# A change to a kernel

A Trainium2 kernel in raw Bass. Each change is traced through the code before it is run; then its result is given, and at the end why.

## The inputs

From the reference program:

~~~python
kernel_name = 'mk_decoder_preln_d2_seqx_r8_9e7971'
~~~

The reference program's inputs, by name, type and shape:

~~~text
x: float32 [4, 512, 128]
ctx_1024: float32 [4, 77, 128]
L0_attn_qkv_w: float32 [128, 384]
L0_attn_qkv_b: float32 [384]
L0_attn_qn_scale: float32 [8]
L0_attn_qn_bias: float32 [8]
L0_attn_kn_scale: float32 [8]
L0_attn_kn_bias: float32 [8]
L0_attn_ttt_gate: float32 [128, 512]
L0_attn_ttt_val: float32 [128, 512]
L0_attn_ttt_proj: float32 [512, 128]
L0_attn_proj_w: float32 [128, 128]
L0_attn_proj_b: float32 [128]
L0_xattn_Wq: float32 [128, 128]
L0_xattn_bq: float32 [128]
L0_xattn_Wk: float32 [128, 128]
L0_xattn_bk: float32 [128]
L0_xattn_Wv: float32 [128, 128]
L0_xattn_bv: float32 [128]
L0_xattn_Wo: float32 [128, 128]
L0_xattn_bo: float32 [128]
L0_ffn_w_up: float32 [512, 128]
L0_ffn_w_down: float32 [128, 512]
L1_attn_Wc: float32 [1280, 128]
L1_attn_bc: float32 [1280]
L1_attn_Wo: float32 [128, 1024]
L1_attn_bo: float32 [128]
L1_xattn_Wq: float32 [128, 512]
L1_xattn_Wkv: float32 [128, 1024]
L1_xattn_Wout: float32 [512, 128]
L1_xattn_gm: float32 [128]
L1_xattn_bm: float32 [128]
L1_xattn_gl: float32 [128]
L1_xattn_bl: float32 [128]
L1_ffn_Wq: float32 [16, 128, 8]
L1_ffn_Wk: float32 [16, 128, 8]
L1_ffn_Wv: float32 [16, 128, 8]
L1_ffn_gate_W: float32 [128, 8]
L1_ffn_W1: float32 [8, 128, 512]
L1_ffn_b1: float32 [8, 512]
L1_ffn_W2: float32 [8, 512, 128]
L1_ffn_b2: float32 [8, 128]
L1_ffn_ln1_g: float32 [128]
L1_ffn_ln1_b: float32 [128]
L1_ffn_ln2_g: float32 [128]
L1_ffn_ln2_b: float32 [128]
~~~

## The kernel

This version passes the check below. Parts that the changes do not touch are left out, as marked.

~~~python
import numpy as np
import concourse.bass as bass
from concourse import mybir
from contextlib import ExitStack
F32 = mybir.dt.float32
BF16 = mybir.dt.bfloat16
F32R = mybir.dt.float32r
U32 = mybir.dt.uint32
ALU = mybir.AluOpType
ACT = mybir.ActivationFunctionType
AX = mybir.AxisListType
BATCH, SEQ, D = 4, 512, 128
P = 128
QT = SEQ // P
TILES = BATCH * QT
CTX = 77
HEADS, HD = 16, 8
# ... lines 18 to 25 left out
XK = SEQ + CTX
# ... lines 27 to 30 left out
def decoder_kernel(nc, x, ctx_1024, qkv_w, qkv_b, qn_scale, qn_bias, kn_scale, kn_bias, ttt_gate, ttt_val,
# ... lines 32 to 35 left out
    with stack:
# ... lines 37 to 40 left out
        X = sb("X", [P, TILES, D])
        ident = sb("ident", [P, P])
        ident_bf = sb("ident_bf", [P, P], BF16)
        causal_bf = sb("causal_bf", [P, P], BF16)
        head_mask = sb("head_mask", [P, HEADS])
# ... lines 46 to 50 left out
        W0T = sb("W0T", [P, 3, D])
        WoA = sb("WoA", [P, GROUPS, D])
        SEL = sb("SEL", [P, GROUPS, D + HEADS])
# ... lines 54 to 60 left out
        WF = sb("WF", [P, 3, HEADS, HD])
# ... lines 62 to 65 left out
        NVEC = 44
        V = sb("V", [P, NVEC])
        vs = sb("vs", [P, 2])
        bc = sb("bc", [P, 7, D])
        BV0, BO0, BO1, G1, C1, G2, C2 = range(7)
        BROW = sb("BROW", [P, 1024], F32R)
        CT_all = sb("CT_all", [P, BATCH, CTX])
        CN_all = sb("CN_all", [P, BATCH, CTX])
# ... lines 74 to 79 left out
        KMA = sb("KMA", [P, 8 * XK])
        VA = sb("VA", [P, 4096])
        VPA = sb("VPA", [P, 2048])
        QXA = sb("QXA", [P, 2048])
        PB = sb("PB", [P, 2, XK])
        YN = sb("YN", [P, QT, D])
        Y2 = sb("Y2", [P, QT, D])
        YT = sb("YT", [P, SEQ])
        YF = sb("YF", [P, QT, D])
        CT = sb("CT", [P, CTX])
        CN = sb("CN", [P, CTX])
# ... lines 91 to 105 left out
        rsums = sb("rsums", [P, QT, HEADS])
# ... lines 107 to 162 left out
        PSUM = stack.enter_context(nc.psum_tensor("PSUM", [P, 8, 512], F32))
        def bank(i, n=512):
            return PSUM[:, i, 0:n]
# ... lines 166 to 169 left out
        class Norm:
            def __init__(self, name):
                self.var, self.rstd, self.done = sem(name + "_var"), sem(name + "_rstd"), sem(name + "_done")
        n_ctx, n_in, n_b = Norm("ctx_ln"), Norm("in_ln"), Norm("batch_ln")
        def ln_vector(dve, norm, n, srcs, dsts, rows=P):
            for j, s in enumerate(srcs):
                nc.vector.bn_stats(st[0:rows, j, :], s)
            dve.drain()
            for j in range(len(srcs)):
                nc.vector.bn_aggr(mv[0:rows, j, :], st[0:rows, j, :])
            dve.drain()
            k = len(srcs)
            nc.vector.tensor_scalar(var[0:rows, 0:k], mv[0:rows, 0:k, 1], LN_EPS, None, ALU.add).then_inc(norm.var, 1)
            dve.wait_ge(norm.rstd, n)
            for j, (s, d) in enumerate(zip(srcs, dsts)):
                last = nc.vector.tensor_scalar(d, s, mv[0:rows, j, 0:1], rstd[0:rows, j:j + 1],
                                               ALU.subtract, ALU.mult)
            last.then_inc(norm.done, 1)
        def ln_pool(pool, norm, n, rows=P, k=QT):
            pool.wait_ge(norm.var, n)
            nc.gpsimd.tensor_tensor(rstd[0:rows, 0:k], var[0:rows, 0:k], neg_half[0:rows, 0:k], ALU.pow)\
                .then_inc(norm.rstd, 1)
# ... lines 192 to 194 left out
        group([vrow[:, :]], V[:, :], NVEC, None)
        group([w0raw[:, i, :] for i in range(3)], W0T[:, :, :])
# ... lines 197 to 202 left out
        group([ctxraw[0:CTX, b, :] for b in range(BATCH)], CT_all[:, :, :], CTX)
        group([wo0pad[:, j, :, :] for j in range(4)], WoA[:, :, :], P, "pads")
        group([idpad[:, j, :, :] for j in range(4)], SEL[:, :, 0:D], P, "pads")
        group([ctxn[0:CTX, b, :] for b in range(BATCH)], CN_all[:, :, :], CTX, "ctx")
# ... lines 207 to 209 left out
        NLN = 8
        NTR = 6
        s_zero = sem("value_pads_zero")
        s_ctx = sem("context_row_ready")
        s_bT, s_bTs = sem("rows_transposed"), sem("rows_T_ready")
        s_pow, s_powd = sem("square_sums_ready"), sem("roots_ready")
        s_rowdone = sem("row_done")
# ... lines 217 to 265 left out
        def attention_vector(dve, b, a, maximum, normalise, copy_out):
# ... lines 267 to 270 left out
            done = 0
            for i in range(U + 1):
# ... lines 273 to 278 left out
                if i == a.group * (done + 1) + 4:
                    out_of(done)
                    done += 1
            for v in range(done, a.groups):
# ... lines 283 to 290 left out
        class Paired:
            def __init__(self, row, causal, opening):
                self.row, self.causal, self.opening = row, causal, opening.split()
            def stacks(self, b, s):
                return (2 * b + self.row) * PAIRS + s
# ... lines 296 to 310 left out
        def paired_tensor(pe, b, a, value, finish, project_values=None):
            T = nc.tensor
            def pick(i):
                keys, s0 = i % 2 == 0, 2 * (i // 2)
                pe.wait_ge(m_parts, 4 * (2 * b + a.row) + (2 if keys else 4))
# ... lines 316 to 340 left out
            def turn_maxima(s):
# ... lines 342 to 348 left out
                for t in range(QT):
                    last = T.matmul(PSUM[96:100, 7, t * P:(t + 1) * P],
                                    maxparts[:, s % 2, t, :, :].rearrange("p e w -> p (e w)").bitcast(F32), ident[:, :],
# ... lines 352 to 380 left out
            def spread(s):
                pe.wait_ge(m_inv, b * PAIRS + s + 1)
                for t in range(QT):
                    for e in range(2):
                        last = T.matmul(PSUM[e * VD:(e + 1) * VD, 7, t * P:(t + 1) * P],
                                        inv[:, 2 * t + e:2 * t + e + 1].to_broadcast([P, VD]), ident[:, :], start=True, stop=True)
                last.then_inc(m_spread, 1)
            def tiles(first, n):
                for i in range(first, min(first + n, 8 * PAIRS)):
                    scores(i // 8, i % 8)
            n = {"v": iter(range(8)), "p": iter(range(PAIRS)), "t": iter(range(12)), "x": iter(range(1))}
            for step in a.opening:
                {"v": project_values, "p": pick, "t": lambda i: tiles(i, 1), "x": turn_maxima}[step](next(n[step]))
            for s in range(PAIRS):
                ahead = 8 * s + 12
                scores_T(s, 0)
                tiles(ahead, 1)
                if s:
                    value(s - 1, 3)
                tiles(ahead + 1, 1)
# ... lines 401 to 403 left out
                tiles(ahead + 2, 2)
                value(s, 0)
                scores_T(s, 2)
                tiles(ahead + 4, 1)
# ... lines 408 to 410 left out
                tiles(ahead + 5, 1)
                scores_T(s, 3)
                tiles(ahead + 6, 1)
                value(s, 2)
                tiles(ahead + 7, 1)
# ... lines 416 to 428 left out
        def paired_scalar(act, b, a, values=None):
            A = nc.scalar
            def stack_rows(i):
# ... lines 432 to 434 left out
                if keys:
                    last = A.activation(KSTACK[:, s0:s0 + 2, :], PSUM[0:64, k:k + 2, :], ACT.Copy)
                else:
                    last = A.activation(QSTACK[:, s0:s0 + 2, :], PSUM[:, k:k + 2, :], ACT.Copy)
                last.then_inc(m_stacked, 1)
            def max_rows(s):
                act.wait_ge(m_turned, a.stacks(b, s + 1))
                A.activation(QSTACK[96:100, s, :], PSUM[96:100, 7, :], ACT.Copy).then_inc(m_rows, 1)
            def copy_out(s):
                if not a.causal or s % 2:
                    v = s // 2 if a.causal else s
                    act.wait_ge(m_values, a.groups(b, v + 1))
                    A.activation(OT[:, v, :], bank(6), ACT.Copy).then_inc(m_outs, 1)
            n = {"v": iter(range(8)), "p": iter(range(PAIRS)), "x": iter(range(1))}
            for step in a.opening:
                if step in n:
                    {"v": values, "p": stack_rows, "x": max_rows}[step](next(n[step]))
# ... lines 452 to 470 left out
        def paired_vector(dve, b, a, values=None):
            Vv = nc.vector
            def maxima(s, j):
                e, t = j // 4, j % 4
                dve.wait_ge(m_scores, 8 * a.stacks(b, s) + j + 1)
                Vv.tensor_reduce(negmax[:, s % 2, e, t:t + 1], bank(j % 2, a.width(t)), AX.X, ALU.max, negate=True)                    .then_inc(m_max, 1)
# ... lines 477 to 489 left out
            def tiles(first, n):
                for i in range(first, min(first + n, 8 * PAIRS)):
                    maxima(i // 8, i % 8)
                    if i % 8 == 7:
                        split_maxima(i // 8)
# ... lines 495 to 499 left out
            n = {"v": iter(range(8)), "t": iter(range(12))}
            for step in a.opening:
                if step in n:
                    {"v": values, "t": lambda i: tiles(i, 1)}[step](next(n[step]))
            for s in range(PAIRS):
                ahead = 8 * s + 12
                tiles(ahead, 2)
                if s and not a.causal:
                    add23(s - 1)
                tiles(ahead + 2, 1)
                if s >= 2 and not a.causal:
                    normalise(s - 2)
                tiles(ahead + 3, 1)
                tiles(ahead + 4, 4)
# ... lines 514 to 520 left out
        def paired_pool(pool, b, a):
            g = nc.gpsimd
            def keys(s):
                for e in range(2):
                    rows = slice(LANE * e, LANE * (e + 1))
                    g.tensor_tensor(KRING[rows, (2 * s + e) % 6, :], KSTACK[rows, s, :],
                                    ones_col[rows, 0:1].to_broadcast([LANE, SEQ]), ALU.mult).then_inc(m_keys, 1)
# ... lines 528 to 549 left out
        s_b_k, s_b_v, s_b_q, s_b_ks, s_b_vs, s_b_qs, s_b_km, s_b_o = (sem("x0_" + n) for n in (
# ... lines 551 to 562 left out
        VP = VPA[:, :].rearrange("p (t h c) -> p t h c", t=QT, h=HEADS)
        QS = QXA[:, 0:512]
        Qraw = QXA[:, 512:1024]
        Kraw = QXA[:, 1024:1536]
        KT0 = QXA[:, 1536:2048]
        KM0 = KMA[:, 0:HEADS * CTX].rearrange("p (h k) -> p h k", h=HEADS)
# ... lines 569 to 592 left out
        GM, BM, GL, BL, BQ0, BK0, BCQ, BCK = range(8)
        B1C = 8
        QSC, QBI, KSC, KBI = range(40, 44)
# ... lines 596 to 610 left out
        def _(sp):
            def load(dst, src, s):
                sp.dma_start(dst, src).then_inc(s, 16)
            load(X[:, :, :], x.rearrange("b (t p) d -> p (b t) d", p=P), s_x)
# ... lines 615 to 618 left out
            for i, w in enumerate((qn_scale, qn_bias, kn_scale, kn_bias)):
                load(vrow[40 + i:41 + i, :].rearrange("o (h d) -> o h d", d=HD),
                     w.rearrange("(o d) -> o d", o=1).unsqueeze(1).to_broadcast([1, HEADS, HD]), s_w0)
# ... lines 622 to 627 left out
            load(ctxraw[0:CTX, :, :], ctx_1024.rearrange("b s d -> s b d"), s_w0)
# ... lines 629 to 638 left out
            for i, w in enumerate((x0_bv, x0_bo, a1_bo, f1_g1, f1_c1, f1_g2, f1_c2)):
                load(bc[:, i, :], w.partition_broadcast(P), s_wr)
# ... lines 641 to 649 left out
            with sp.Fori(0, BATCH) as b:
                sp.wait_ge(s_rowdone, b + 1)
                sp.dma_start(out[bass.ds(b, 1), :, :].rearrange("o (t p) d -> p (o t) d", p=P),
                             X[:, bass.ds(b * QT, QT), :]).then_inc(s_out, 16)
            sp.wait_ge(s_out, 16 * BATCH)
        N_W0, N_WT, N_WR = 16 * 23, 16 * 8, 16 * 17
        @block.gpsimd
        def _(pool):
            g = nc.gpsimd
            g.memset(ident[:, :], 0.0)
            g.memset(ones[:, :], 1.0)
            g.memset(head_mask[:, :], 1.0)
# ... lines 662 to 668 left out
            g.memset(SEL[:, :, D:D + HEADS], 0.0)
# ... lines 670 to 677 left out
            g.affine_select(out=ident[:, :], in_=ident[:, :], compare_op=ALU.not_equal, fill=1.0, base=0,
                            pattern=[[-1, P]], channel_multiplier=1)
            g.affine_select(out=head_mask[:, :], in_=head_mask[:, :], compare_op=ALU.is_ge, fill=0.0, base=0,
                            pattern=[[-HD, HEADS]], channel_multiplier=1)
# ... lines 682 to 692 left out
            g.affine_select(out=SEL[:, :, D:D + HEADS], in_=SEL[:, :, D:D + HEADS], compare_op=ALU.not_equal, fill=1.0, base=-HD,
                            pattern=[[P, GROUPS], [-LANE, HEADS]], channel_multiplier=1)
# ... lines 695 to 700 left out
            for i in range(6):
                g.tensor_copy(KRING[:, i, :], row_mask[:, i % 2:i % 2 + 1].to_broadcast([P, SEQ]))
            pool.drain()
            g.affine_select(out=head_mask[:, :], in_=head_mask[:, :], compare_op=ALU.is_ge, fill=0.0, base=HD - 1,
                            pattern=[[HD, HEADS]], channel_multiplier=-1)
            g.tensor_copy(ident_bf[:, :], ident[:, :])
            g.tensor_scalar(idpad[:, :, :, 0:HD], ident[:, :].rearrange("p (j g c) -> p j g c", j=4, g=4),
# ... lines 708 to 710 left out
            g.tensor_copy(wo0pad[:, :, :, 0:HD], w0raw[:, 3, :].rearrange("p (j g c) -> p j g c", j=4, g=4))\
                .then_inc(s_pad, 1)
            ln_pool(pool, n_ctx, 1, CTX)
            with pool.Fori(0, BATCH) as c:
                ln_pool(pool, n_in, c + 1)
            with pool.Fori(0, STEPS) as step:
                for t in range(TILES):
                    n, par = step * TILES + t, t % 2
                    pool.wait_ge(s_t, n + 1)
                    g.tensor_tensor(zz, sg[par], t1[par], ALU.mult)
                    if t >= 2:
                        pool.wait_ge(s_dgu, n - 1)
                    g.tensor_tensor(ww[par], sg[par], t1[par], ALU.add)
                    pool.drain()
                    g.tensor_tensor(ww[par], ww[par], zz, ALU.subtract)
                    pool.drain()
                    pool.wait_ge(s_uc, n + 1)
# ... lines 728 to 740 stand in the diff
                    g.tensor_tensor(root[:, i, :], ssq[:, i, :], pos_half[:, 0:QT], ALU.pow).then_inc(s_powd, 1)
                norm()
                paired_pool(pool, b, full)
                norm()
                norm()
# ... lines 746 to 753 stand in the diff
            pe.wait_ge(s_const, 1)
            pe.wait_ge(s_w0, N_W0)
            pe.wait_ge(s_absum, 1)
            T.matmul(bank(7, 2), ones[:, :], sm[:, 0:2], start=True, stop=True).then_inc(s_thr, 1)
            for i, (srcs, dst, rows, after) in enumerate(prep):
                if after == "pads":
                    pe.wait_ge(s_pad, 1)
                if after == "ctx":
                    pe.wait_ge(n_ctx.done, 1)
                if after == "tern":
# ... lines 764 to 766 left out
                for j, s in enumerate(srcs):
                    last = T.transpose(PSUM[:, i % 7, j * rows:(j + 1) * rows], s, ident[0:rows, 0:rows])
# ... lines 769 to 771 left out
            with pe.Fori(0, BATCH) as c:
                pe.wait_ge(n_in.done, c + 1)
                for j in range(QT):
                    last = T.transpose(PSUM[:, 0, j * P:(j + 1) * P], YN[:, j, :], ident[:, :])
                last.then_inc(s_yT, 1)
                pe.wait_ge(s_yTs, c + 1)
                for j in range(QT):
                    T.matmul(PSUM[:, 1 + j, 0:384], YT[:, j * P:(j + 1) * P], wqkv, start=True, stop=True)\
                        .then_inc(s_qkv, 1)
                for w in range(2):
                    pe.wait_ge(s_qk, c + 1)
                    for j in range(QT):
                        last = T.transpose(PSUM[:, 5 + w, j * P:(j + 1) * P], qkvs[:, j, w, :], ident[:, :])
                    last.then_inc(s_qkT, 1)
            pe.wait_ge(s_qkTs, 2 * BATCH)
            pe.wait_ge(s_kn, BATCH)
            with pe.Fori(0, STEPS) as step:
# ... lines 789 to 796 left out
                for t in range(TILES):
                    n, par = step * TILES + t, t % 2
                    pe.wait_ge(s_h, n + 1)
                    for m in range(M):
                        last = T.transpose(PSUM[:, 2, m * P:(m + 1) * P], hh[par][:, m * P:(m + 1) * P], ident[:, :])
# ... lines 802 to 812 left out
                    T.transpose(PSUM[:, 3, 128:256], dp, ident[:, :]).then_inc(s_dpT, 1)
# ... lines 814 to 819 left out
                for i in range(3):
                    pe.wait_ge(s_x0, step * 3 + i + 1)
                    for m in range(M):
                        last = T.transpose(PSUM[:, 1 + i, m * P:(m + 1) * P], nx[i][:, m * P:(m + 1) * P], ident[:, :])
# ... lines 824 to 847 left out
            with pe.Fori(0, BATCH) as c:
                q = QTall[:, bass.ds(c * SEQ, SEQ)]
                for m in range(M):
                    n = c * M + m
                    if m >= 2:
                        pe.wait_ge(s_fh, n - 1)
                    T.matmul(bank(m % 2), gate[:, m * P:(m + 1) * P], q, start=True, stop=True).then_inc(s_fg, 1)
                    T.matmul(bank(2 + m % 2), val[:, m * P:(m + 1) * P], q, start=True, stop=True).then_inc(s_fu, 1)
                for m in range(M):
                    pe.wait_ge(s_fh, c * M + m + 1)
                    last = T.matmul(bank(4), proj[:, m, :], fh[:, m, :], start=(m == 0), stop=(m == M - 1))
                last.then_inc(s_fo, 1)
                pe.wait_ge(s_fos, c + 1)
                for j in range(QT):
# ... lines 862 to 878 stand in the diff
                        for k in range(n):
                            last = T.matmul(PSUM[:, dst, j * P:(j + 1) * P], OT[:, k, j * P:(j + 1) * P], weights[:, k, :],
                                            start=(k == 0), stop=(k == n - 1))
                    last.then_inc(s, 1)
                def turn4(k):
# ... lines 884 to 898 stand in the diff
                                    start=True, stop=True)
                def turn(k):
                    for g in range(GH):
                        last = T.transpose(PSUM[0:CTX, 2 + k % 2, g * P:(g + 1) * P], PB[:, k % 2, g * CTX:(g + 1) * CTX],
                                           ident[:, :])
                    return last
                def value(v):
                    for g in range(GH):
                        last = T.matmul(PSUM[g * LANE:(g + 1) * LANE, 4 + v % 2, :], VP[0:CTX, 0, 4 * v + g, :],
                                        PT0[0:CTX, v % 2, g, :], start=True, stop=True)
# ... lines 909 to 912 left out
                turn_rows(YN)
                for t in range(QT):
                    T.matmul(bank(t), YT[:, t * P:(t + 1) * P], upT[:, :], start=True, stop=True).then_inc(s_c_u, 1)
                for t in range(QT):
# ... lines 917 to 919 left out
                    for m in range(M):
                        last = T.transpose(PSUM[:, 4 + t % 2, m * P:(m + 1) * P], HC[:, t, m * P:(m + 1) * P], ident[:, :])
# ... lines 922 to 928 left out
                turn_rows(YN)
                T.matmul(bank(1), WcT[:, P:2 * P], YT[:, :], start=True, stop=True).then_inc(s_d_q, 1)
                T.matmul(bank(0), WcT[:, 0:P], YT[:, :], start=True, stop=True).then_inc(s_d_q, 1)
                def project_values(n):
                    if n >= 2:
                        pe.wait_ge(s_d_vs, b * 8 + n - 1)
                    T.matmul(bank(6 + n % 2), YT[:, (n // 2) * P:(n // 2 + 1) * P],
# ... lines 936 to 959 left out
                turn_rows(Y2, extra=1)
                for p in range(4):
                    T.matmul(bank(p), Wq1[:, p * P:(p + 1) * P], YT[:, :], start=True, stop=True).then_inc(s_e_q, 1)
                for p in range(4):
# ... lines 964 to 966 left out
                    T.matmul(bank(kb), Wkv1[:, p * P:(p + 1) * P], YT[:, :], start=True, stop=True)
                    T.matmul(bank(kb + 1, CTX), Wkv1[:, p * P:(p + 1) * P], CN[:, :], start=True, stop=True)\
                        .then_inc(s_e_k, 1)
                for c in range(5):
                    if c < 4:
                        pe.wait_ge(s_e_qs, b * 4 + c + 1)
                        T.matmul(bank(c), YT[:, c * P:(c + 1) * P], Wkv1[:, 512:1024], start=True, stop=True)\
                            .then_inc(s_e_v, 1)
                    else:
                        pe.wait_ge(s_e_ks, b * 4 + 3)
                        T.matmul(PSUM[0:CTX, 4, :], CN[:, :], Wkv1[:, 512:1024], start=True, stop=True)\
# ... lines 978 to 980 left out
                def score(i):
                    h, t, sb_ = i // 4, i % 4, 2 * (i % 2)
                    T.matmul(bank(sb_), QX[:, h // 2, t * P:(t + 1) * P], KM8[:, h, 0:SEQ], start=True, stop=True)
                    return T.matmul(bank(sb_ + 1, CTX), QX[:, h // 2, t * P:(t + 1) * P], KM8[:, h, SEQ:XK],
                                    start=True, stop=True)
                def turn(k):
                    for c in range(4):
                        T.transpose(PSUM[:, 4 + k % 2, c * P:(c + 1) * P], PB[:, k % 2, c * P:(c + 1) * P], ident[:, :])
                    if k >= 1:
                        pe.wait_ge(s_moved, ax.unit(b, k))
                    return T.transpose(PSUM[0:CTX, 7, 0:P], PB[:, k % 2, SEQ:XK], ident[:, :])
                def value(v):
                    for c in range(5):
                        rows = P if c < 4 else CTX
# ... lines 995 to 1002 left out
                turn_rows(YN)
                for i in (1, 0):
                    T.matmul(bank(i), WF[:, i, :, :].rearrange("p h d -> p (h d)"), YT[:, :], start=True, stop=True)\
                        .then_inc(s_f_q, 1)
                for c in range(QT):
                    last = T.matmul(PSUM[:, 6, c * P:(c + 1) * P], YT[:, c * P:(c + 1) * P],
                                    WF[:, 2, :, :].rearrange("p h d -> p (h d)"), start=True, stop=True)
                last.then_inc(s_f_v, 1)
                def value(s, c):
# ... lines 1012 to 1018 left out
                    for lane in range(4):
                        st_, h = s - 1 + lane // 2, 2 * (s - 1) + lane
                        last = T.matmul(PSUM[lane * LANE:(lane + 1) * LANE, 6, c * P:SEQ], VP[:, c, h, :],
# ... lines 1022 to 1024 left out
                def finish(first, n):
                    for g in range(first, first + n):
                        pe.wait_ge(m_outs, causal.groups(b, g + 1))
                        for j in range(QT):
                            last = T.matmul(bank(2 + j, D + HEADS), OT[:, g, j * P:(j + 1) * P], SEL[:, g, :],
# ... lines 1030 to 1034 left out
                turn_rows(YF, norm_done=False)
                for t in range(QT):
                    last = T.matmul(PSUM[:, 6, t * E:(t + 1) * E], YT[:, t * P:(t + 1) * P], gateW[:, :],
                                    start=True, stop=True)
                last.then_inc(s_f_g, 1)
                def up(e):
                    for m in range(M):
                        if e >= 1:
                            pe.wait_ge(s_f_hs, (b * E + e - 1) * M + m + 1)
                        T.matmul(bank(m), W1[:, e, m * P:(m + 1) * P], YT[:, :], start=True, stop=True).then_inc(s_f_h, 1)
# ... lines 1045 to 1055 left out
                pe.wait_ge(s_f_c, b + 1)
                for t in range(QT):
                    last = T.transpose(PSUM[0:E, 7, t * P:(t + 1) * P], comb[:, t, :], ident[:, :])
                last.then_inc(s_f_cT, 1)
                down(0)
                pe.wait_ge(s_f_cTs, b + 1)
                for t in range(QT):
                    last = T.matmul(PSUM[:, 6, t * P:(t + 1) * P], combT[:, t * P:(t + 1) * P], b2r[:, :],
                                    start=True, stop=True)
                last.then_inc(s_f_b2, 1)
# ... lines 1066 to 1073 stand in the diff
            for i, (srcs, dst, rows, after) in enumerate(prep):
                n = len(srcs) * rows
                act.wait_ge(s_tr, i + 1)
                if after == "ctx":
                    A.activation(dst, PSUM[:, i % 7, 0:n].rearrange("p (b s) -> p b s", b=BATCH), ACT.Identity,
                                 bias=V[:, BM:BM + 1], scale=V[:, GM:GM + 1]).then_inc(s_ev, 1)
                else:
                    A.activation(dst, PSUM[:, i % 7, 0:n].rearrange("p (b s) -> p b s", s=rows) if len(dst.shape) == 3
                                 else PSUM[:, i % 7, 0:n], ACT.Copy).then_inc(s_ev, 1)
                if i == 0:
                    act.wait_ge(s_ev, 1)
            A.activation(vs[:, 0:1], V[:, BQ0:BQ0 + 1], ACT.Copy, scale=HD ** -0.5)
            A.activation(vs[:, 1:2], V[:, BCQ:BCQ + 1], ACT.Copy, scale=HD ** -0.5)
            A.activation(aI, ident[:, :], ACT.Copy, scale=NS_A)
            with act.Fori(0, BATCH) as c:
                act.wait_ge(s_yT, c + 1)
                A.activation(YT[:, :], bank(0), ACT.Copy).then_inc(s_yTs, 1)
# ... lines 1091 to 1095 left out
                A.activation(QTall[:, bass.ds(c * SEQ, SEQ)], bank(5), ACT.Identity, scale=V[:, QSC:QSC + 1],
                             bias=V[:, QBI:QBI + 1]).then_inc(s_qkTs, 1)
                act.wait_ge(s_qkT, 2 * c + 2)
                A.activation(KTall[:, bass.ds(c * SEQ, SEQ)], bank(6), ACT.Identity, scale=V[:, KSC:KSC + 1],
                             bias=V[:, KBI:KBI + 1]).then_inc(s_qkTs, 1)
            with act.Fori(0, STEPS) as step:
                def gate_val(t):
# ... lines 1103 to 1107 left out
                    A.activation(us[par], bank(1), ACT.Copy).then_inc(s_uc, 1)
                gate_val(0)
                for t in range(TILES):
                    n = step * TILES + t
                    act.wait_ge(s_hT, n + 1)
                    A.activation(hTs, bank(2), ACT.Copy).then_inc(s_hTs, 1)
# ... lines 1114 to 1116 left out
                    A.activation(dpT, PSUM[:, 3, 128:256], ACT.Copy).then_inc(s_dpTs, 1)
# ... lines 1118 to 1121 left out
                for i in range(3):
                    act.wait_ge(s_xt0, step * 3 + i + 1)
                    A.activation(nxT[i], bank(1 + i), ACT.Copy).then_inc(s_xt0s, 1)
                with act.Fori(0, NS_ITERS) as it:
                    k = (step * NS_ITERS + it) * 3
                    for i in range(3):
                        act.wait_ge(s_A, k + i + 1)
                        A.activation(nA[i], PSUM[:, i, 0:P], ACT.Copy).then_inc(s_As, 1)
                    for i, bx in enumerate((3, 5, 7)):
                        act.wait_ge(s_XN, k + i + 1)
                        act.wait_ge(s_XTN, k + i + 1)
                        A.activation(nx[i], bank(bx), ACT.Copy).then_inc(s_XNs, 1)
            with act.Fori(0, BATCH) as c:
                for m in range(M):
                    n = c * M + m
                    act.wait_ge(s_fg, n + 1)
# ... lines 1138 to 1156 stand in the diff
                                            bias=nmax[:, i % 2, g:g + 1], accum_out=rsum[:, i % 2, g:g + 1])
                    return last
                def move(k):
                    j, t = k // 4, k % 4
                    return A.activation(PT0[0:CTX, j % 2, :, t * P:(t + 1) * P],
                                        PSUM[0:CTX, 2 + k % 2, :].rearrange("p (g q) -> p g q", g=4), ACT.Copy)
                attention_scalar(act, b, a0, exp, move)
                rows_T()
                act.wait_ge(s_c_r1, b + 1)
                for t in range(QT):
                    act.wait_ge(s_c_u, b * QT + t + 1)
                    A.activation(HC[:, t, :], bank(t), ACT.Gelu, scale=root[:, 0, t:t + 1]).then_inc(s_c_g, 1)
                for t in range(QT):
                    act.wait_ge(s_c_T, b * QT + t + 1)
                    A.activation(HTC[:, t, :], bank(4 + t % 2), ACT.Copy).then_inc(s_c_Ts, 1)
                def exp_at(base, width):
                    def exp(i):
                        w = width(i)
                        return A.activation(PB[:, i % 2, 0:w], PSF[:, base(i):base(i) + w], ACT.Exp, bias=nmax[:, i % 2, 0:1],
                                            accum_out=rsum[:, i % 2, 0:1])
                    return exp
                rows_T()
                act.wait_ge(s_d_q, 2 * b + 1)
                A.activation(Kraw, bank(1), ACT.Identity, bias=V[:, BCK:BCK + 1]).then_inc(s_d_qb, 1)
                act.wait_ge(s_d_q, 2 * b + 2)
                A.activation(Qraw, bank(0), ACT.Identity, scale=HD ** -0.5, bias=vs[:, 1:2]).then_inc(s_d_qb, 1)
                def values(n):
                    act.wait_ge(s_d_v, b * 8 + n + 1)
                    A.activation(V1[:, n // 2, 512 * (n % 2):512 * (n % 2 + 1)], bank(6 + n % 2), ACT.Copy, scale=SLOPE)\
                        .then_inc(s_d_vx, 1)
                paired_scalar(act, b, full, values)
                rows_T(V[:, GL:GL + 1], V[:, BL:BL + 1])
                for p in range(4):
                    act.wait_ge(s_e_q, b * 4 + p + 1)
                    A.activation(QX[:, p, :], bank(p), ACT.Copy, scale=XD ** 0.5).then_inc(s_e_qs, 1)
                for c in range(5):
                    rows = P if c < 4 else CTX
                    act.wait_ge(s_e_v, b * 5 + c + 1)
                    A.activation(VX[0:rows, c, :], PSUM[0:rows, c, :], ACT.Copy).then_inc(s_e_vs, 1)
                def move(k):
                    h, t = k // 4, k % 4
                    A.activation(PTe[0:CTX, h % 3, 4, t * P:(t + 1) * P], PSUM[0:CTX, 7, 0:P], ACT.Copy)
                    return A.activation(PTe[:, h % 3, 0:4, t * P:(t + 1) * P],
                                        bank(4 + k % 2).rearrange("p (c q) -> p c q", c=4), ACT.Copy)
                attention_scalar(act, b, ax, exp_at(lambda i: 1024 * (i % 2), lambda i: XK), move)
                rows_T()
                act.wait_ge(s_f_q, 2 * b + 1)
                A.activation(Kraw, bank(1), ACT.Copy).then_inc(s_f_qs, 1)
                act.wait_ge(s_f_q, 2 * b + 2)
                A.activation(Qraw, bank(0), ACT.Copy, scale=D ** -0.5).then_inc(s_f_qs, 1)
                paired_scalar(act, b, causal)
                rows_T()
                def relu(e):
                    if e >= 2:
                        act.wait_ge(s_f_dn, b * E + e - 1)
                    for m in range(M):
                        act.wait_ge(s_f_h, (b * E + e) * M + m + 1)
                        A.activation(HE[:, e % 2, m, :], bank(m), ACT.Relu, bias=V[:, B1C + e * M + m:B1C + e * M + m + 1])\
                            .then_inc(s_f_hs, 1)
                relu(0)
                act.wait_ge(s_f_d, b + 1)
                A.activation(tw[:, 1, :], tw[:, 0, :], ACT.Exp).then_inc(s_f_e, 1)
                relu(1)
                act.wait_ge(s_f_cT, b + 1)
# ... lines 1221 to 1227 stand in the diff
            def head_groups(ap):
                return ap.rearrange("p t w (h d) -> p (t w h) d", d=HD)
            dve.wait_ge(s_w0, N_W0)
            Vv.tensor_reduce(sm[:, 0:1], upraw, AX.X, ALU.add, apply_absolute_value=True)
            Vv.tensor_reduce(sm[:, 1:2], downraw, AX.X, ALU.add, apply_absolute_value=True).then_inc(s_absum, 1)
            dve.wait_ge(s_thr, 1)
            Vv.tensor_scalar(sm[:, 2:4], bank(7, 2), 0.5 / (HID * D), None, ALU.mult)
            dve.drain()
            Vv.tensor_scalar(sm[:, 4:6], sm[:, 2:4], -1.0, None, ALU.mult)
            dve.drain()
# ... lines 1238 to 1246 left out
            ln_vector(dve, n_ctx, 1, [ctxraw[0:CTX, b, :] for b in range(BATCH)],
                      [ctxn[0:CTX, b, :] for b in range(BATCH)], CTX)
# ... lines 1249 to 1253 left out
            Vv.tensor_scalar(biasraw[tail, :], biasraw[tail, :], ident[tail, 97:98], None, ALU.mult)
            dve.drain()
            Vv.scalar_tensor_tensor(BROW[tail, :], BROW[tail, :].bitcast(F32), ident[tail, 96:97], biasraw[tail, :],
# ... lines 1257 to 1260 left out
            for dst, src in ((kscale, kscale8), (kbias, kbias8)):
                Vv.tensor_copy(dst.rearrange("p (h d) -> p h d", d=HD), src.unsqueeze(1).to_broadcast([P, HEADS, HD]))
            with dve.Fori(0, BATCH) as c:
                ln_vector(dve, n_in, c + 1, [X[:, bass.ds(c * QT + j, 1), :].rearrange("p o d -> p (o d)") for j in range(QT)],
                          [YN[:, j, :] for j in range(QT)])
                for j in range(QT):
                    dve.wait_ge(s_qkv, c * QT + j + 1)
                    Vv.tensor_tensor(qkvs[:, j, :, :].rearrange("p w d -> p (w d)"), PSUM[:, 1 + j, 0:256], bqkv[:, 0:256], ALU.add)
                    last = Vv.tensor_tensor(Vn[:, bass.ds(c * QT + j, 1), :].rearrange("p o d -> p (o d)"), PSUM[:, 1 + j, 256:384],
# ... lines 1270 to 1272 left out
                Vv.tensor_reduce(normw[:, 0:128], sq4.rearrange("p (g d) -> p g d", d=HD), AX.X, ALU.add).then_inc(s_ss, 1)
# ... lines 1274 to 1278 left out
                g3 = VA[:, 0:1024].rearrange("p (g d) -> p g d", d=HD)
                Vv.tensor_tensor(g3, g3, normw[:, 0:128].unsqueeze(2).to_broadcast([P, P, HD]), ALU.mult).then_inc(s_qk, 1)
                dve.drain()
                Vv.tensor_tensor(kraw, qkvs[:, :, 1, :], kscale.unsqueeze(1).to_broadcast([P, QT, D]), ALU.mult)
                dve.drain()
                Vv.tensor_tensor(Kn[:, bass.ds(c * QT, QT), :], kraw, kbias.unsqueeze(1).to_broadcast([P, QT, D]), ALU.add)\
# ... lines 1285 to 1341 left out
            with dve.Fori(0, BATCH) as c:
# ... lines 1343 to 1347 left out
                    dve.wait_ge(s_fu, n + 1)
                    Vv.tensor_tensor(fh[:, m, :], bank(2 + m % 2), ft[:, m % 2, :], ALU.mult).then_inc(s_fh, 1)
                dve.wait_ge(s_fy, c + 1)
                xs = X[:, bass.ds(c * QT, QT), :]
                Vv.tensor_tensor(Y2[:, :, :], PSUM[:, 5, :].rearrange("p (t d) -> p t d", d=D),
                                 bproj.unsqueeze(1).to_broadcast([P, QT, D]), ALU.add)
                dve.drain()
                Vv.tensor_tensor(xs, xs, Y2[:, :, :], ALU.add).then_inc(s_fx, 1)
            Vv.memset(VPA[:, :], 0.0)
            dve.drain()
# ... lines 1358 to 1365 stand in the diff
                def tiles(y):
                    return [y[:, j, :] for j in range(QT)]
                def norm(src, dst):
                    dve.drain()
                    ln_vector(dve, n_b, b * NLN + next(lns), src, dst)
                def rows(i):
                    return bc[:, i, :].unsqueeze(1).to_broadcast([P, QT, D])
                def tok(n):
                    return bank(n).rearrange("p (t d) -> p t d", d=D)
                def split(i, raw):
                    Vv.tensor_copy(PARTS[:, 2 * i, :], raw).then_inc(m_parts, 1)
                    dve.drain()
                    Vv.tensor_tensor(PARTS[:, 2 * i + 1, :], raw, PARTS[:, 2 * i, :].bitcast(F32), ALU.subtract)\
                        .then_inc(m_parts, 1)
                def normaliser(width):
                    def normalise(k):
                        Vv.reciprocal(rinv[:, k % 2, 0:1], rsum[:, k % 2, 0:1])
                        dve.drain()
                        w = width(k)
                        return Vv.tensor_scalar(PB[:, k % 2, 0:w], PB[:, k % 2, 0:w], rinv[:, k % 2, 0:1], None, ALU.mult)
                    return normalise
                def maximum_of(base, width):
# ... lines 1388 to 1400 stand in the diff
                def normalise(k):
                    Vv.reciprocal(rinv[:, k % 2, :], rsum[:, k % 2, :])
                    dve.drain()
                    p3 = PB[:, k % 2, 0:4 * CTX].rearrange("p (g k) -> p g k", g=4)
                    return Vv.tensor_tensor(p3, p3, rinv[:, k % 2, :].unsqueeze(2).to_broadcast([P, 4, CTX]), ALU.mult)
                attention_vector(dve, b, a0, maximum, normalise, lambda v: Vv.tensor_copy(OT[:, v, :], bank(4 + v % 2)))
                dve.wait_ge(s_b_o, b + 1)
                Vv.tensor_tensor(Y2[:, :, :], tok(6), rows(BO0), ALU.add)
                dve.drain()
                Vv.tensor_tensor(xs, xs, Y2[:, :, :], ALU.add)
                norm([xt(j) for j in range(QT)], tiles(YN))
                dve.drain()
                for j in range(QT):
                    last = Vv.tensor_tensor_reduce(out=KMA[:, j * P:(j + 1) * P], in0=YN[:, j, :], in1=YN[:, j, :], scale=1.0,
# ... lines 1415 to 1420 left out
                for j in range(QT):
                    dve.wait_ge(s_c_g, b * QT + j + 1)
                    last = Vv.tensor_tensor_reduce(out=KMA[:, 512 * (j + 1):512 * (j + 2)], in0=HC[:, j, :], in1=HC[:, j, :],
                                                   scale=1.0, scalar=0.0, op0=ALU.mult, op1=ALU.add, accum_out=ssq[:, 1, j:j + 1])
# ... lines 1425 to 1431 left out
                for j in range(QT):
                    Vv.scalar_tensor_tensor(xt(j), PSUM[:, 6, j * P:(j + 1) * P], root[:, 1, j:j + 1], xt(j), ALU.mult, ALU.add)
                norm([xt(j) for j in range(QT)], tiles(YN))
# ... lines 1435 to 1444 left out
                Vv.tensor_tensor(xs, xs, YN[:, :, :], ALU.add)
# ... lines 1446 to 1451 left out
                norm([xt(j) for j in range(QT)], tiles(YN))
                norm(tiles(YN), tiles(Y2))
# ... lines 1454 to 1463 left out
                norm([xt(j) for j in range(QT)], tiles(YN))
# ... lines 1465 to 1468 left out
                Vv.tensor_copy(VP[:, :, :, 0:HD].rearrange("p t h d -> p (t h) d"),
                               bank(6).rearrange("p (g d) -> p g d", d=HD)).then_inc(s_f_vs, 1)
                paired_vector(dve, b, causal)
                dve.wait_ge(s_f_o, b + 1)
                Vv.reciprocal(rsums[:, :, :], PSUM[:, 2:6, D:D + HEADS])
                dve.drain()
                for j in range(QT):
                    Vv.tensor_tensor(Y2[:, j, :].rearrange("p (h d) -> p h d", d=HD), bank(2 + j, D).rearrange("p (h d) -> p h d", d=HD),
                                     rsums[:, j, :].unsqueeze(2).to_broadcast([P, HEADS, HD]), ALU.mult)
                norm(tiles(Y2), tiles(Y2))
# ... lines 1479 to 1483 left out
                Vv.tensor_tensor(YF[:, :, :], Y2[:, :, :], YN[:, :, :], ALU.add).then_inc(s_f_y, 1)
# ... lines 1485 to 1504 left out
                    Vv.tensor_scalar(comb2[:, j, :], iota8[:, :], topf[:, j, 1:2], tw[:, 3, j:j + 1], ALU.is_equal, ALU.mult)
                dve.drain()
                Vv.tensor_tensor(comb[:, :, :], comb[:, :, :], comb2[:, :, :], ALU.add).then_inc(s_f_c, 1)
                dve.wait_ge(s_f_b2, b + 1)
                Vv.tensor_copy(Y2[:, :, :], tok(6))
                for e in range(E):
                    dve.drain()
                    dve.wait_ge(s_f_dn, b * E + e + 1)
                    for j in range(QT):
# ... lines 1514 to 1519 stand in the diff
                dve.drain()
                Vv.tensor_tensor(Y2[:, :, :], Y2[:, :, :], rows(C2), ALU.add)
                dve.drain()
                Vv.tensor_tensor(YF[:, :, :], YF[:, :, :], Y2[:, :, :], ALU.add)
                dve.drain()
                Vv.tensor_tensor(xs, xs, YF[:, :, :], ALU.add).then_inc(s_rowdone, 1)
_INS = ["x", "ctx_1024", "L0_attn_qkv_w", "L0_attn_qkv_b", "L0_attn_qn_scale", "L0_attn_qn_bias", "L0_attn_kn_scale",
        "L0_attn_kn_bias", "L0_attn_ttt_gate", "L0_attn_ttt_val", "L0_attn_ttt_proj", "L0_attn_proj_w",
        "L0_attn_proj_b", "L0_xattn_Wq", "L0_xattn_bq", "L0_xattn_Wk", "L0_xattn_bk", "L0_xattn_Wv", "L0_xattn_bv",
# ... lines 1529 to 1532 left out
def kernel(**inputs):
# ... lines 1534 to 1543 left out
    out = nc.dram_tensor("out_dram", (BATCH, SEQ, D), F32, kind="ExternalOutput").ap()
# ... lines 1545 to 1547 left out
~~~

## The check

Each version is built for the chip and then run in the instruction-level simulator with its race detector on. The run must end, and the outputs must be finite and agree with the reference within bounds. A version can fail by a data race, a semaphore race, a deadlock, NaN or inf, wrong values, a read of memory that it has not written, or a refusal by the build. The simulator fills memory that was never written with NaN and refuses most reads of bytes that still belong to an earlier tile.

## Change 1, to the kernel above

~~~diff
--- before.py
+++ after.py
@@ -728,13 +728,16 @@
                     g.tensor_tensor(ww[par], ww[par], us[par], ALU.mult).then_inc(s_w, 1)
                 pool.wait_ge(s_tots, step + 1)
                 g.tensor_tensor(sm[:, 8:11], sm[:, 4:7], pos_half[:, 0:3], ALU.pow).then_inc(s_nrt, 1)
+            def next_row(n):
+                row = n % BATCH
+                g.tensor_copy(CT[:, :], CT_all[:, bass.ds(row, 1), :].rearrange("p o s -> p (o s)"))
+                g.tensor_copy(CN[:, :], CN_all[:, bass.ds(row, 1), :].rearrange("p o s -> p (o s)")).then_inc(s_ctx, 1)
+            next_row(0)
+            ln_pool(pool, n_b, 1)
             with pool.Fori(0, BATCH) as b:
-                g.tensor_copy(CT[:, :], CT_all[:, bass.ds(b, 1), :].rearrange("p o s -> p (o s)"))
-                g.tensor_copy(CN[:, :], CN_all[:, bass.ds(b, 1), :].rearrange("p o s -> p (o s)")).then_inc(s_ctx, 1)
-                ln = iter(range(1, NLN + 1))
+                ln = iter(range(2, NLN + 2))
                 def norm():
                     ln_pool(pool, n_b, b * NLN + next(ln))
-                norm()
                 norm()
                 for i in range(2):
                     pool.wait_ge(s_pow, 2 * b + i + 1)
@@ -746,8 +749,10 @@
                 norm()
                 paired_pool(pool, b, causal)
                 norm()
+                next_row(b + 1)
                 norm()
-                pool.wait_ge(s_rowdone, b + 1)
+                norm()
+            pool.wait_ge(s_rowdone, BATCH)
         @block.tensor
         def _(pe):
             T = nc.tensor
@@ -862,17 +867,35 @@
                     last = T.matmul(PSUM[:, 5, j * P:(j + 1) * P], foT[:, j * P:(j + 1) * P], pw, start=True, stop=True)
                 last.then_inc(s_fy, 1)
                 pe.wait_ge(s_fx, c + 1)
+            def turn_tiles(src):
+                for j in range(QT):
+                    last = T.transpose(PSUM[:, 7, j * P:(j + 1) * P], src[:, j, :], ident[:, :])
+                last.then_inc(s_bT, 1)
+            def project_context(n):
+                pe.wait_ge(s_ctx, n + 1)
+                T.matmul(bank(7, CTX), W0T[:, 1, :], CT[:, :], start=True, stop=True).then_inc(s_b_k, 1)
+                T.matmul(PSUM[0:CTX, 6, 0:P], CT[:, :], W0T[:, 2, :], start=True, stop=True).then_inc(s_b_v, 1)
+            def turn_first(n):
+                pe.wait_ge(n_b.done, n * NLN + 1)
+                pe.wait_ge(s_b_ks, n + 1)
+                pe.wait_ge(s_b_vs, n + 1)
+                turn_tiles(YN)
+            def project_queries(n):
+                pe.wait_ge(s_bTs, n * NTR + 1)
+                T.matmul(bank(6), W0T[:, 0, :], YT[:, :], start=True, stop=True).then_inc(s_b_q, 1)
+            pe.wait_ge(s_zero, 1)
+            project_context(0)
+            turn_first(0)
+            project_queries(0)
             with pe.Fori(0, BATCH) as b:
-                lns = iter(range(1, NLN + 1))
-                trs = iter(range(1, NTR + 1))
+                lns = iter(range(2, NLN + 2))
+                trs = iter(range(2, NTR + 2))
                 def turn_rows(src, norm_done=True, extra=0):
                     for _ in range(extra):
                         next(lns)
                     if norm_done:
                         pe.wait_ge(n_b.done, b * NLN + next(lns))
-                    for j in range(QT):
-                        last = T.transpose(PSUM[:, 7, j * P:(j + 1) * P], src[:, j, :], ident[:, :])
-                    last.then_inc(s_bT, 1)
+                    turn_tiles(src)
                     pe.wait_ge(s_bTs, b * NTR + next(trs))
                 def project(dst, n, weights, s):
                     for j in range(QT):
@@ -884,15 +907,8 @@
                     for c in range(4):
                         last = T.transpose(PSUM[:, 2 + k % 2, c * P:(c + 1) * P], PB[:, k % 2, c * P:(c + 1) * P], ident[:, :])
                     return last
-                pe.wait_ge(s_ctx, b + 1)
-                T.matmul(bank(4, CTX), W0T[:, 1, :], CT[:, :], start=True, stop=True).then_inc(s_b_k, 1)
-                T.matmul(PSUM[0:CTX, 5, 0:P], CT[:, :], W0T[:, 2, :], start=True, stop=True).then_inc(s_b_v, 1)
-                turn_rows(YN)
-                T.matmul(bank(6), W0T[:, 0, :], YT[:, :], start=True, stop=True).then_inc(s_b_q, 1)
                 pe.wait_ge(s_b_qs, b + 1)
                 pe.wait_ge(s_b_km, b + 1)
-                pe.wait_ge(s_b_vs, b + 1)
-                pe.wait_ge(s_zero, 1)
                 def score(i):
                     j, t = i // 4, i % 4
                     return T.matmul(bank(i % 2, 4 * CTX), QS[:, t * P:(t + 1) * P], KM0[:, 4 * j:4 * j + 4, :],
@@ -1066,8 +1082,13 @@
                 for e in range(1, E):
                     if e + 1 < E:
                         up(e + 1)
+                    if e == 5:
+                        project_context(b + 1)
+                    if e == 6:
+                        turn_first(b + 1)
+                    if e == 7:
+                        project_queries(b + 1)
                     down(e)
-                pe.wait_ge(s_rowdone, b + 1)
         @block.scalar
         def _(act):
             A = nc.scalar
@@ -1138,19 +1159,24 @@
                     A.activation(fsg[:, m % 2, :], bank(m % 2), ACT.Sigmoid).then_inc(s_fs, 1)
                 act.wait_ge(s_fo, c + 1)
                 A.activation(foT, bank(4), ACT.Copy).then_inc(s_fos, 1)
+            def context_keys(n):
+                act.wait_ge(s_b_k, n + 1)
+                A.activation(KT0[:, 0:CTX], bank(7, CTX), ACT.Identity, bias=V[:, BK0:BK0 + 1]).then_inc(s_b_ks, 1)
+            def first_queries(n):
+                act.wait_ge(s_bT, n * NTR + 1)
+                A.activation(YT[:, :], bank(7), ACT.Copy).then_inc(s_bTs, 1)
+                act.wait_ge(s_b_q, n + 1)
+                A.activation(QS, bank(6), ACT.Identity, scale=HD ** -0.5, bias=vs[:, 0:1]).then_inc(s_b_qs, 1)
+            context_keys(0)
+            first_queries(0)
             with act.Fori(0, BATCH) as b:
-                trs = iter(range(1, NTR + 1))
+                trs = iter(range(2, NTR + 2))
                 def rows_T(scale=None, bias=None):
                     act.wait_ge(s_bT, b * NTR + next(trs))
                     if scale is None:
                         A.activation(YT[:, :], bank(7), ACT.Copy).then_inc(s_bTs, 1)
                     else:
                         A.activation(YT[:, :], bank(7), ACT.Identity, scale=scale, bias=bias).then_inc(s_bTs, 1)
-                act.wait_ge(s_b_k, b + 1)
-                A.activation(KT0[:, 0:CTX], bank(4, CTX), ACT.Identity, bias=V[:, BK0:BK0 + 1]).then_inc(s_b_ks, 1)
-                rows_T()
-                act.wait_ge(s_b_q, b + 1)
-                A.activation(QS, bank(6), ACT.Identity, scale=HD ** -0.5, bias=vs[:, 0:1]).then_inc(s_b_qs, 1)
                 def exp(i):
                     for g in range(GH):
                         last = A.activation(PB[:, i % 2, g * CTX:(g + 1) * CTX], PSUM[:, i % 2, g * CTX:(g + 1) * CTX], ACT.Exp,
@@ -1221,7 +1247,10 @@
                 A.activation(combT, PSUM[0:E, 7, :], ACT.Copy).then_inc(s_f_cTs, 1)
                 for e in range(2, E):
                     relu(e)
-                act.wait_ge(s_rowdone, b + 1)
+                    if e == 6:
+                        context_keys(b + 1)
+                first_queries(b + 1)
+            act.wait_ge(s_rowdone, BATCH)
         @block.vector
         def _(dve):
             Vv = nc.vector
@@ -1358,8 +1387,24 @@
             Vv.memset(VP[:, :, :, HD:HD + 1], 1.0).then_inc(s_zero, 1)
             dve.wait_ge(s_wr, N_WR)
             dve.drain()
+            def context_values(n):
+                dve.wait_ge(s_b_v, n + 1)
+                Vv.tensor_tensor(VP[0:CTX, 0, :, 0:HD], PSUM[0:CTX, 6, 0:P].rearrange("p (h d) -> p h d", d=HD),
+                                 bc[0:CTX, BV0, :].rearrange("p (h d) -> p h d", d=HD), ALU.add).then_inc(s_b_vs, 1)
+            def context_masked(n):
+                dve.wait_ge(s_b_ks, n + 1)
+                Vv.tensor_tensor(KM0, KT0[:, 0:CTX].unsqueeze(1).to_broadcast([P, HEADS, CTX]),
+                                 head_mask[:, :].unsqueeze(2).to_broadcast([P, HEADS, CTX]), ALU.mult).then_inc(s_b_km, 1)
+            def first_norm(n):
+                row = n % BATCH
+                ln_vector(dve, n_b, n * NLN + 1,
+                          [X[:, bass.ds(row * QT + j, 1), :].rearrange("p o d -> p (o d)") for j in range(QT)],
+                          [YN[:, j, :] for j in range(QT)])
+            first_norm(0)
+            context_values(0)
+            context_masked(0)
             with dve.Fori(0, BATCH) as b:
-                lns = iter(range(1, NLN + 1))
+                lns = iter(range(2, NLN + 2))
                 xs = X[:, bass.ds(b * QT, QT), :]
                 def xt(j):
                     return X[:, bass.ds(b * QT + j, 1), :].rearrange("p o d -> p (o d)")
@@ -1388,13 +1433,6 @@
                     def maximum(i):
                         return Vv.tensor_reduce(nmax[:, i % 2, 0:1], PSF[:, base(i):base(i) + width(i)], AX.X, ALU.max, negate=True)
                     return maximum
-                dve.wait_ge(s_b_v, b + 1)
-                Vv.tensor_tensor(VP[0:CTX, 0, :, 0:HD], PSUM[0:CTX, 5, 0:P].rearrange("p (h d) -> p h d", d=HD),
-                                 bc[0:CTX, BV0, :].rearrange("p (h d) -> p h d", d=HD), ALU.add).then_inc(s_b_vs, 1)
-                norm([xt(j) for j in range(QT)], tiles(YN))
-                dve.wait_ge(s_b_ks, b + 1)
-                Vv.tensor_tensor(KM0, KT0[:, 0:CTX].unsqueeze(1).to_broadcast([P, HEADS, CTX]),
-                                 head_mask[:, :].unsqueeze(2).to_broadcast([P, HEADS, CTX]), ALU.mult).then_inc(s_b_km, 1)
                 def maximum(i):
                     return Vv.tensor_reduce(nmax[:, i % 2, :], bank(i % 2, 4 * CTX).rearrange("p (g k) -> p g k", g=4),
                                             AX.X, ALU.max, negate=True)
@@ -1514,6 +1552,13 @@
                         last = Vv.scalar_tensor_tensor(Y2[:, j, :], PSUM[:, 4 + e % 2, j * P:(j + 1) * P], comb[:, j, e:e + 1],
                                                        Y2[:, j, :], ALU.mult, ALU.add)
                     last.then_inc(s_f_acc, 1)
+                    if e == 1:
+                        dve.drain()
+                        first_norm(b + 1)
+                        next(lns)
+                    if e == 5:
+                        context_values(b + 1)
+                        context_masked(b + 1)
                 norm(tiles(Y2), tiles(Y2))
                 dve.drain()
                 Vv.tensor_tensor(Y2[:, :, :], Y2[:, :, :], rows(G2), ALU.mult)
~~~

### Trace

1. The hunks, in the diff's order.
 - Pool: `next_row(n)` copies `CT_all`/`CN_all` row `n % BATCH` into `CT`/`CN` and increments `s_ctx`. Row 0 and norm 1 are hoisted, and `ln` becomes `range(2, NLN + 2)`.
 - Pool tail: `next_row(b + 1)` and one more `norm()` are added. The per-row `s_rowdone` wait moves behind the loop.
 - PE prologue: `project_context` (banks 7 and 6), `turn_first` (bank 7), `project_queries` (bank 6), and iterators starting at 2.
 - PE row start: the projections in banks 4, 5 and 6 leave, together with the waits on `s_b_vs` and `s_zero`.
 - PE expert loop: the three helpers run for row b + 1 at e = 5, 6 and 7. The `s_rowdone` wait leaves.
 - ACT: `context_keys`, `first_queries`, `trs` from 2; keys at e = 6, queries after the experts.
 - DVE prologue: `context_values`, `context_masked`, `first_norm`, `lns` from 2. The row-start block leaves.
 - DVE expert loop: `first_norm(b + 1)` and `next(lns)` at e = 1, context work at e = 5.

2. Prologue semaphores. Pool runs `next_row(0)`, so `s_ctx` = 1, then `ln_pool(pool, n_b, 1)` waits for `n_b.var` >= 1. DVE runs `first_norm(0)`, whose count is 0*8+1 = 1: var = 1, rstd = 1, done = 1. PE's `project_context(0)` waits for `s_ctx` >= 1, writes bank 7 and bank 6, and increments `s_b_k` and `s_b_v`. ACT drains bank 7 (`s_b_ks` = 1). DVE drains bank 6 (`s_b_vs` = 1). Nothing in this chain waits on a later item, so it closes.

3. Does PE overwrite bank 7 or 6 while another engine still reads it? The Trainium skill's PSUM page says that two engines on one bank and quadrant at once raise a collision. `turn_first` waits on `s_b_ks` and `s_b_vs` before it transposes into bank 7, and `project_queries` writes bank 6 after those waits. The query matmul also waits for `s_bTs` >= 1, so YT is complete. Closed by those three waits.

4. Are the waits removed from PE's row start still covered? `pe.wait_ge(s_zero, 1)` now stands before the loop. `s_b_vs` >= n + 1 is in `turn_first(n)`, which runs before row n's `score` and `value` work. `s_b_qs` and `s_b_km` are still waited for in the row. Covered.

5. Do the `CT`/`CN` copies for row b + 1 collide with PE's reads of row b? PE reads `CN` in the `Wkv1` matmuls of the second cross-attention. Pool's `next_row(b + 1)` follows norm 7, whose var increment DVE issues after `dve.wait_ge(s_f_o, b + 1)`. PE increments that semaphore at the later causal attention, and the skill says that matmuls complete in program order. This closes.

6. Norm numbering on Pool for b = 0. The loop has one norm before the `range(2)` roots loop, one after it, `paired_pool(full)`, three norms, `paired_pool(causal)`, one norm, `next_row`, and two norms. That is 1+1+3+1+2 = 8 with values 2 to 9. The k-th of them waits for `n_b.var` >= k + 1 and then increments `n_b.rstd` by one. Before the change there were 8 per row, which agrees with `NLN = 8`.

7. Norm numbering on DVE for b = 0. The prologue gives var = 1. The printed calls in the loop are: xt to YN after the first attention (2), xt to YN after the GELU block (3), xt to YN (4), YN to Y2 (5), xt to YN before the causal attention (6), and Y2 to Y2 after it (7). These agree with Pool's order around both attentions. On entry to the expert loop var = rstd = done = 7.

8. The expert loop at e = 1. `last.then_inc(s_f_acc, 1)` is issued, then a drain, then `first_norm(b + 1)` with n = 1. Its count argument is `n * NLN + 1` = 1*8+1 = 9. Inside `ln_vector` the `tensor_scalar` with `.then_inc(norm.var, 1)` raises var from 7 to 8. Next comes `dve.wait_ge(norm.rstd, n)` with n = 9.

9. Can rstd reach 9 here? Pool's seventh loop norm waits for var >= 8, passes, and raises rstd to 8. Its eighth waits for var >= 9. The ninth var increment comes only from `norm(tiles(Y2), tiles(Y2))` after the expert loop, which DVE can issue only once it has left `first_norm`. So DVE waits for rstd >= 9 with rstd = 8, and Pool waits for var >= 9 with var = 8. Each needs the other.

10. Could a left-out norm close the gap? `lns` holds eight values, 2 to 9. `next(lns)` spends one for the hoisted norm and the final `norm` needs another. At most six other norms can precede e = 1 without exhausting the iterator, so `first_norm(1)` is at best the eighth norm. Pool's own iterator also stops at 9. `NLN` is unchanged. The `next(lns)` skip gives 9 to the final norm, which really is the ninth, but the hoisted norm names 9 as well where its place is 8.

11. Does PE's side carry the same miscount? `turn_first(1)` at e = 6 waits for `n_b.done` >= 9. Even with the rstd wait satisfied, done would be only 8 there. The ninth done belongs to the final norm, behind DVE's `s_f_dn` waits for e = 6 and 7, and PE issues `down(6)` only after `turn_first`. This is a second cycle of the same origin.

12. Does another fault come before DVE stops? The YN overwrite at e = 1 sits behind the stuck rstd wait, so it is never issued. The statistics only read X row 1, written in an earlier phase by DVE, with drains in between. PE's reuse of bank 6 at e = 5 comes after `Vv.tensor_copy(Y2[:, :, :], tok(6))` on DVE. The waits inside `down` are left out, but that copy precedes DVE's e = 0 accumulation. If `down` throttles on `s_f_acc`, as its two-bank output suggests, PE stops before e = 5. Unseen lines decide that, and no printed line shows a race.

13. Operand legality. The Pool copies are SBUF to SBUF. DVE's `context_values` takes one input from PSUM and one from SBUF. ACT writes SBUF from banks 7 and 6. `row = n % BATCH` on a loop value is a register expression; for the last row, 4 % 4 = 0 keeps the slice inside X and `CT_all`. Nothing printed shows a refusal.

14. Weighing. The norm-count cycle of steps 8 and 9 is met in the first row on every schedule, because it depends only on counts. The cycle in step 11 lies behind it. The forecast is a hang in the first trip of the row loop, with DVE waiting on `batch_ln_rstd` for 9 and Pool on `batch_ln_var` for 9.

Verdict before the run: it deadlocks (chance of passing: 2 in 100).

### Result

The version deadlocked.

~~~text
DeadlockException: Deadlock detected!
simulate(): machine quiescent with 45 timeline(s) still parked — deadlock:
  core 0 I-4198: parked on SemWait { wait: SyncWait { sync_type: semaphore, id: 202, ant_name: Some("moe_added"), wait_mode: sem_ge_reg, wait_value: None, wait_reg: Some("PE_tmp_1553") }, receive_overhead_ns: 29 }
  core 0 I-643: parked on SemWait { wait: SyncWait { sync_type: semaphore, id: 118, ant_name: Some("batch_ln_var"), wait_mode: sem_ge_reg, wait_value: None, wait_reg: Some("Pool_tmp_640") }, receive_overhead_ns: 35 }
[cut]
~~~

## Trying a fix

Steps 8 to 11 found it. The message shows Pool parked on `batch_ln_var` and PE on `moe_added`; it is cut before any DVE line. The hoisted norm is eighth, so `first_norm(b + 1)` must name `b * NLN + 8`, and the patch has `turn_first(b + 1)` name it too; row 0 keeps 1.

~~~diff
--- before.py
+++ after.py
@@ -876,6 +876,6 @@
                 T.matmul(bank(7, CTX), W0T[:, 1, :], CT[:, :], start=True, stop=True).then_inc(s_b_k, 1)
                 T.matmul(PSUM[0:CTX, 6, 0:P], CT[:, :], W0T[:, 2, :], start=True, stop=True).then_inc(s_b_v, 1)
-            def turn_first(n):
-                pe.wait_ge(n_b.done, n * NLN + 1)
+            def turn_first(n, count):
+                pe.wait_ge(n_b.done, count)
                 pe.wait_ge(s_b_ks, n + 1)
                 pe.wait_ge(s_b_vs, n + 1)
@@ -886,5 +886,5 @@
             pe.wait_ge(s_zero, 1)
             project_context(0)
-            turn_first(0)
+            turn_first(0, 1)
             project_queries(0)
             with pe.Fori(0, BATCH) as b:
@@ -1086,5 +1086,5 @@
                         project_context(b + 1)
                     if e == 6:
-                        turn_first(b + 1)
+                        turn_first(b + 1, b * NLN + NLN)
                     if e == 7:
                         project_queries(b + 1)
@@ -1396,10 +1396,10 @@
                 Vv.tensor_tensor(KM0, KT0[:, 0:CTX].unsqueeze(1).to_broadcast([P, HEADS, CTX]),
                                  head_mask[:, :].unsqueeze(2).to_broadcast([P, HEADS, CTX]), ALU.mult).then_inc(s_b_km, 1)
-            def first_norm(n):
+            def first_norm(n, count):
                 row = n % BATCH
-                ln_vector(dve, n_b, n * NLN + 1,
+                ln_vector(dve, n_b, count,
                           [X[:, bass.ds(row * QT + j, 1), :].rearrange("p o d -> p (o d)") for j in range(QT)],
                           [YN[:, j, :] for j in range(QT)])
-            first_norm(0)
+            first_norm(0, 1)
             context_values(0)
             context_masked(0)
@@ -1555,6 +1555,5 @@
                     if e == 1:
                         dve.drain()
-                        first_norm(b + 1)
-                        next(lns)
+                        first_norm(b + 1, b * NLN + next(lns))
                     if e == 5:
                         context_values(b + 1)
~~~

The iterator gives 8 to the hoisted norm and 9 to the final one, matching Pool's order, and PE waits for the eighth `done`. Row b + 1 then starts at 10, as all engines count. The transposes already agree: the hoisted one is `(b + 1) * NTR + 1`. What remains is a fault the hang hid, such as a left-out user of `QXA`, `KMA` or `VPA` during the expert loop; the printed waits order every other reuse. Chance of passing: 84 in 100.

The patched version passed the check.

The pass confirms the new counts, in the simulator; the patched version was not run on a chip. The patch cures the fault and gives up no overlap. No run tested the `turn_first` hunk alone. "The printed waits order every other reuse" claims too much: the waits inside `down`, on which the reuse of banks 4 to 6 rests, are left out. The named risk to `QXA`, `KMA` or `VPA` was a guess at left-out users.

## Why change 1 failed

The deciding rule comes from the code: a wait must name a count that is reachable without passing that wait. Before the change each row's first norm stood at the row start, behind all eight norms of the row before it, so `b * NLN + 1` was its true place on every engine. A chip would hang too, since the Trainium skill's page on debugging hangs lists unsatisfiable semaphore waits as a cause. That was not run.

The trace in hindsight. The forecast was right, and by the real cause. Steps 8 and 9 decided it, with step 10 excluding an unseen norm. Step 11's second impossible wait is real in the code, but the run likely stopped PE before it; the patched version does not have it. Step 12 left open, on left-out lines of `down`, where PE would stop. The parked `moe_added` wait likely answers that: in the throttle on the accumulations. The pass of the patched version supports the closures of steps 3 to 5 in the simulator only.

To carry over. When a numbered handshake such as a norm is moved ahead of others in the previous trip, recount its position among all increments of that semaphore; a start-of-row formula like `n * NLN + 1` no longer names its place.
